# A change to a kernel

A Trainium2 kernel in raw Bass. Each change is traced through the code before it is run; then its result is given, and at the end why.

## The inputs

From the reference program:

~~~python
kernel_name = 'mk_flamingo_gated_d2_seqx_r4_e5d1b3'
~~~

The reference program's inputs, by name, type and shape:

~~~text
x: float32 [8, 100, 256]
ctx_768: float32 [8, 361, 192]
g_xattn: float32 [2]
g_ffn: float32 [2]
L0_xattn_Wq: float32 [256, 256]
L0_xattn_bq: float32 [256]
L0_xattn_Wk: float32 [192, 256]
L0_xattn_bk: float32 [256]
L0_xattn_Wv: float32 [192, 256]
L0_xattn_bv: float32 [256]
L0_xattn_W1: float32 [256, 512]
L0_xattn_b1: float32 [512]
L0_xattn_W2: float32 [512, 256]
L0_xattn_b2: float32 [256]
L0_ffn_w_router: float32 [256, 8]
L0_ffn_w1: float32 [8, 256, 1024]
L0_ffn_b1: float32 [8, 1024]
L0_ffn_w2: float32 [8, 1024, 256]
L0_ffn_b2: float32 [8, 256]
L1_xattn_W_d2v: float32 [256, 192]
L1_xattn_b_d2v: float32 [256]
L1_xattn_W_img: float32 [256, 256]
L1_xattn_b_img: float32 [256]
L1_xattn_W_txt: float32 [256, 256]
L1_xattn_b_txt: float32 [256]
L1_xattn_W_att0: float32 [128, 256]
L1_xattn_b_att0: float32 [128]
L1_xattn_W_att1: float32 [128, 256]
L1_xattn_b_att1: float32 [128]
L1_xattn_W_f1: float32 [1024, 512]
L1_xattn_b_f1: float32 [1024]
L1_xattn_W_f2: float32 [256, 1024]
L1_xattn_b_f2: float32 [256]
L1_ffn_sim_matrix: float32 [256, 16]
L1_ffn_gates: float32 [16]
L1_ffn_q_proj: float32 [16, 256, 128]
L1_ffn_k_proj: float32 [16, 256, 128]
L1_ffn_v_proj: float32 [16, 256, 128]
L1_ffn_o_proj: float32 [16, 128, 256]
~~~

## The kernel

This version passes the check below. Parts that the changes do not touch are left out, as marked.

~~~python
from contextlib import ExitStack
import concourse.bass as bass
import numpy as np
from concourse import mybir
ALU = mybir.AluOpType
ACT = mybir.ActivationFunctionType
AX = mybir.AxisListType
F32 = mybir.dt.float32
BF16 = mybir.dt.bfloat16
I32 = mybir.dt.int32
U32 = mybir.dt.uint32
RMAX = bass.bass_isa.ReduceOp.max
RADD = bass.bass_isa.ReduceOp.add
P = 128
B, N, D = 8, 100, 256
T = B * N
HT = T // 2
M, DT = 361, 192
KC = DT // 2
H, HD = 16, 16
CH = [(0, 121), (121, 121), (242, 119)]
CW = 121
F0 = 512
E0, FE = 8, 1024
KF = FE // P
SLOTS = P
OVER = T // SLOTS
TILES = E0 + OVER
E1, HE = 16, 128
BIT_F = 1024
STAGE = 14004
VW = HD + 1
UNITS = 13
OWN = (0, 3, 6)
MAGIC = 12582912.0
EPS = 1e-5
BIG = 1e30
CONST = {}
_at = 0
for _name, _w in (("ident", P), ("ones", P), ("before", N), ("quadmask", 4), ("lower", E0 * E0),
                  ("bounds", OVER), ("base", E0), ("rev8", E0), ("rev16", E1), ("over", OVER)):
    CONST[_name] = (_at, _at + _w)
    _at += _w
CONST_W = _at
COLS = {"bq": 0, "bk": 2, "b1": 4, "d2v": 8, "img": 10, "att": 12, "txt": 14, "f1": 16, "bv": 24}
COLS_W = 28
ROWS = {"bv": (0, 256), "b2": (256, 512), "att": (512, 768), "f2": (768, 1024),
        "gates": (1024, 1040), "gx": (1040, 1042), "gf": (1042, 1044)}
ROWS_W = 1044
TERN = {}
_at = 0
for _name, _p, _w in (("d2v", KC, 512), ("img", P, 512), ("txt", P, 512), ("att0", P, 256),
                      ("att1", P, 256), ("f1", P, 4096), ("f2", P, 2048)):
    TERN[_name] = (_p, _w, _at)
    _at += _w
TERN_W = _at
TERN_NAMES = list(TERN)
RAW = {}
_at = 0
for _name in ("f1", "f2", "txt", "att0", "att1", "d2v", "img"):
    RAW[_name] = _at
    _at += TERN[_name][1]
def shape_constants():
    c = np.zeros((P, CONST_W), np.float32)
    def put(name, value):
        a, b = CONST[name]
        c[:, a:b][:value.shape[0]] = value
    i = np.arange(P)
    put("ident", np.eye(P, dtype=np.float32))
    put("ones", np.ones((P, P), np.float32))
    put("before", (i[:N, None] < i[None, :N]).astype(np.float32))
    put("quadmask", (i[:, None] % 64 // HD == i[None, :4]).astype(np.float32))
    e = np.arange(E0)
    put("lower", np.tile((e[None, :] < e[:, None]).astype(np.float32).reshape(1, -1), (P, 1)))
    put("bounds", np.tile(np.arange(1, OVER + 1, dtype=np.float32) * SLOTS, (P, 1)))
    put("base", np.tile(e.astype(np.float32) * SLOTS, (P, 1)))
    put("rev8", np.tile((E0 - e).astype(np.float32), (P, 1)))
    put("rev16", np.tile((E1 - np.arange(E1)).astype(np.float32), (P, 1)))
    put("over", np.tile(np.arange(OVER, dtype=np.float32), (P, 1)))
    return c
def flamingo(nc, d):
    ctx = ExitStack()
    with ctx:
        def sb(name, shape, dt=F32):
            return ctx.enter_context(nc.sbuf_tensor(name, shape, dt))
        def sem(name):
            return ctx.enter_context(nc.semaphore(name))
# ... lines 88 to 102 left out
        w_a = sb("w_a", [P, 1552])
# ... lines 104 to 106 left out
        region = sb("region", [P, 11552])
        stage = sb("stage", [P, STAGE])
        banks = ctx.enter_context(nc.psum_tensor("bank", [P, 8, 512], F32))
        psum = [banks[:, i, :] for i in range(8)]
        def const(name, n=P):
            a, b = CONST[name]
            return consts[0:n, a:b]
        ident = const("ident")
        def raw(name):
            p, w, _ = TERN[name]
            return stage[0:p, RAW[name]:RAW[name] + w]
        def weight(name):
            p, w, at = TERN[name]
            return tern[0:p, at:at + w]
        ctx_a = region[:, 0:5776].rearrange("p (k b m) -> p k b m", k=2, b=B)
        qa = region[:, 5776:8664].bitcast(BF16).rearrange("p (k b m) -> p k b m", k=2, b=B)
        qb = region[:, 8664:11552].bitcast(BF16).rearrange("p (k b m) -> p k b m", k=2, b=B)
        kvT_cols = kvT[:, :, :, :].rearrange("p k b m -> p (k b m)")
        kT = kvt_region[:, 0:2 * B * M].rearrange("p (k b m) -> p k b m", k=2, b=B)
        v_all = stage[0:CW, STAGE - 3 * B * H * VW:].rearrange("p (r c h w) -> p r c h w", r=B, c=3, h=H)
        v_b = [v_all[:, B - 1 - b] for b in range(B)]
        xT_cols = xT[:, :, :].rearrange("p k t -> p (k t)")
        qm = [xT_cols[:, u * 8 * N:(u + 1) * 8 * N].rearrange("p (t j n) -> p t j n", t=2, j=4) for u in range(2)]
        probsT = [cols_of[0:CW, a:a + 12 * 4 * N].rearrange("p (c i n) -> p c i n", c=3, i=4)
                  for cols_of, a in ((region, 5776), (kvT_cols, 0))]
        nmT = [kvT_cols[:, 5200 + 200 * u:5400 + 200 * u].bitcast(BF16) for u in range(2)]
        zo = kvT_cols[:, 4800:5200]
        at = [0]
        def cut(n):
            at[0] += n
            return stage[:, at[0] - n:at[0]]
        qT = xn_region[:, 0:2 * T].rearrange("p (k t) -> p k t", k=2)
# ... lines 139 to 148 left out
        at[0] = 6144
# ... lines 150 to 154 left out
        ys = [cut(D) for _ in range(2)]
        y_tok = cut(B * D)[0:N].rearrange("p (b n) -> p b n", b=B)
        at[0] = 0
# ... lines 158 to 166 left out
        at[0] = 0
# ... lines 168 to 173 left out
        def cut_r(n):
            at_r[0] += n
            return region[:, at_r[0] - n:at_r[0]]
# ... lines 177 to 189 left out
        nmax = sb("nmax", [N, 2, H])
        nres = sb("nres", [N, H])
        recip = sb("recip", [N, H])
        ones_bf = sb("ones_bf", [P, CW], BF16)
# ... lines 194 to 220 left out
        S = {n: sem(n) for n in (
            "small_in", "x_in", "raw_in", "ctx_half_in0", "ctx_half_in1", "ffn_in", "w_abs", "w_abs_all", "tern_ready",
            "ln_var", "ln_std", "ln_out", "ln_turned", "xT_ready",
            "max_part", "max_all", "quantised", "layer_mm", "layer_out", "kv_mm", "kv_out",
            "q_mm", "q_out",
            "pv_mm", "o_out",
            "h0_mm", "h0_out", "y0_mm", "x1_done",
            "logit_mm", "logit_a", "logit_e", "onehot_done", "rank_mm", "slot_done", "te_done", "zeroed",
            "scattered", "w1_in0", "w1_in1", "w2_in0", "w2_in1", "xs_in0", "xs_in1", "xs_turned", "xs_out",
            "h_mm", "h_out_a", "h_out_v", "y_mm", "y_out", "y_stored0", "y_stored1", "y_free", "gathered0", "gathered1", "gathered2", "gathered3", "x2_done",
            "txt_mm", "txt_out", "fsum_done", "bs_mm", "bmax", "bexp", "bnorm", "bturned", "bturn_out",
            "bpv_mm", "f_done", "f1_mm", "f1_out", "q1_done", "f2_mm", "h1_scale", "h1_scaled", "x3_done",
            "sq_done", "simsq_done", "simn_mm", "lg_mm", "lg_act", "lg_vec", "w_done", "wT_mm", "wT_out",
            "wT_stored", "w0_mm", "p_in0", "p_in1", "wb_in0", "wb_in1", "xw_done", "qkv_mm", "qkv_out",
            "vt_mm", "vt_out", "ls_mm", "lmax", "lexp", "lnorm", "lturned", "lturn_out", "lpv_mm", "o_ready",
            "o_in0", "o_in1", "wz_in0", "wz_in1", "z_done", "out_mm", "yT_out", "y_turned", "x4_done",
# ... lines 237 to 240 left out
        def add_out(dve, a, b):
            dve.wait_ge(S["bpv_mm"], B * a + b + 1)
            dst = fT[:, :, b * N:(b + 1) * N]
            dve.scalar_tensor_tensor(dst, psum[5 + b % 2][:, None, 0:N].to_broadcast([P, 2, N]), 0.1, dst,
                                     ALU.mult, ALU.add).then_inc(S["f_done"], 1)
        @block.sync
        def _(sp):
            sp.dma_start(w_a[0:KC, 512:1536], d["w_a"][0:KC, 512:1536]).then_inc(S["w_kv_in"], 16)
            for h in range(2):
                sp.dma_start(ctx_a[0:KC, :, 4 * h:4 * h + 4], d["ctxT"][:, :, 4 * h:4 * h + 4])\
                    .then_inc(S[f"ctx_half_in{h}"], 16)
            sp.dma_start(consts[:, :], d["consts"]).then_inc(S["small_in"], 16)
            sp.dma_start(w_a[:, 0:512], d["w_a"][:, 0:512]).then_inc(S["small_in"], 16)
            sp.dma_start(cols[:, 0:24], d["cols"]).then_inc(S["small_in"], 16)
            sp.dma_start(rows[:, :], d["rows"].to_broadcast([P, ROWS_W])).then_inc(S["small_in"], 16)
            sp.dma_start(w_a[:, 1536:1552], d["w_a"][:, 1536:1552]).then_inc(S["small_in"], 16)
            sp.dma_start(sim[:, :, :], d["sim"]).then_inc(S["small_in"], 16)
            for k in range(2):
# ... lines 259 to 265 left out
            def load_expert(u, e):
                sp.dma_start(e_w1[u], d["e_w1"][e]).then_inc(S[f"w1_in{u}"], 16)
            def load_expert_2(u, e):
                sp.dma_start(e_w2[u], d["e_w2"][e]).then_inc(S[f"w2_in{u}"], 16)
            def load_bias(u, e):
                sp.dma_start(e_b1[u], d["e_b1"][e]).then_inc(S[f"w2_in{u}"], 16)
                sp.dma_start(e_b2[u], d["e_b2"][bass.ds(e, 1), :].to_broadcast([P, D])).then_inc(S[f"w2_in{u}"], 16)
# ... lines 273 to 279 left out
            def reload(u, t, e):
                sp.wait_ge(S["h_mm"], t * 2 - 2)
                load_expert(u, e)
                sp.wait_ge(S["y_mm"], t - 1)
                load_expert_2(u, e)
                sp.wait_ge(S["y_out"], t + 1)
                load_bias(u, e)
# ... lines 287 to 294 left out
            def load_weights(u, e):
                sp.dma_start(w_bc[u], d["w_dram"][bass.ds(e, 1), :].to_broadcast([P, T])).then_inc(S[f"wb_in{u}"], 16)
            def load_proj(u, e):
                sp.dma_start(p_w[u], d["p_qkv"][e]).then_inc(S[f"p_in{u}"], 16)
# ... lines 299 to 311 left out
            def load_out(u, e):
                sp.dma_start(w_bc[u], d["w_dram"][bass.ds(e, 1), :].to_broadcast([P, T])).then_inc(S[f"wz_in{u}"], 16)
            def load_out_w(u, e):
                sp.dma_start(o_w[u], d["p_o"][e]).then_inc(S[f"o_in{u}"], 16)
# ... lines 316 to 329 left out
        @block.gpsimd
        def _(pool):
            def reduce_all(n, col, op):
                pool.wait_ge(S["max_part"], n)
                pool.partition_all_reduce(scol[:, col + 1:col + 2], scol[:, col:col + 1], P, op)\
                    .then_inc(S["max_all"], 1)
            pool.sem_inc(S["y_free"], 2)
            pool.memset(zero_tile[:, :], 0.0).then_inc(S["zero_tile_set"], 1)
            reduce_all(1, 0, RMAX)
            pool.wait_ge(S["w_abs"], 1)
            pool.partition_all_reduce(wabs[:, 7:12], wabs[:, 0:5], P, RADD).then_inc(S["w_abs_all"], 1)
            def below(name):
                i, p = TERN_NAMES.index(name), TERN[name][0]
                return pool.tensor_scalar(weight(name), raw(name), ws[0:p, 1, i:i + 1], None, ALU.is_lt)
            def spread_q(b):
                if b >= 2:
                    pool.wait_ge(S["y_mm_a"], UNITS * (b - 1))
                pool.tensor_tensor(qm[b % 2], qT[:, :, None, b * N:(b + 1) * N].to_broadcast([P, 2, 4, N]),
                                   const("quadmask")[:, None, :, None].to_broadcast([P, 2, 4, N]),
                                   ALU.mult).then_inc(S["qm_done"], 1)
            pool.wait_ge(S["q_out"], 4)
            spread_q(0)
            spread_q(1)
            reduce_all(2, 4, RMAX)
            pool.wait_ge(S["large_abs"], 1)
            pool.partition_all_reduce(wabs[:, 12:14], wabs[:, 5:7], P, RADD).then_inc(S["w_abs_all"], 1)
            i, p = TERN_NAMES.index("txt"), TERN["txt"][0]
            below("txt").then_inc(S["pool_step"], 1)
            pool.wait_ge(S["pool_step"], 1)
            pool.tensor_scalar(raw("txt"), raw("txt"), wabs[0:p, i:i + 1], None, ALU.is_gt).then_inc(S["pool_step"], 1)
            pool.wait_ge(S["pool_step"], 2)
            pool.tensor_tensor(weight("txt"), raw("txt"), weight("txt"), ALU.subtract).then_inc(S["txt_ready"], 1)
            spread_q(2)
            pool.wait_ge(S["thresholds"], 1)
            below("f1").then_inc(S["below_done"], 1)
            spread_q(3)
            below("f2").then_inc(S["below_done"], 1)
            for b in range(4, B):
                spread_q(b)
            reduce_all(3, 8, RMAX)
            pool.wait_ge(S["zero_tile_set"], 1)
            for t in range(TILES + 2):
                pool.dma_start(d["x_slots"][t * SLOTS:(t + 1) * SLOTS, :], zero_tile[:, :])\
                    .then_inc(S["zeroed"], 16)
            pool.wait_ge(S["zeroed"], 16 * (TILES + 2))
            pool.wait_ge(S["slot_done"], 1)
            for b in range(B):
# ... lines 377 to 379 left out
            def load_tile(u, t):
                pool.dma_start(xs[u], d["x_slots"][bass.ds(t * SLOTS, SLOTS), :]).then_inc(S[f"xs_in{u}"], 16)
            load_tile(0, 0)
            load_tile(1, 1)
            with pool.Fori(0, TILES // 2) as i:
                for u in range(2):
                    t = i * 2 + u
                    pool.wait_ge(S["xs_turned"], i * 2 + (u + 1))
                    load_tile(u, i * 2 + (u + 2))
                    pool.wait_ge(S["y_out"], i * 2 + (u + 3))
                    pool.dma_start(d["y_slots"][bass.ds(t * SLOTS, SLOTS), :], ys[u])\
                        .then_inc(S[f"y_stored{u}"], 16)
                    pool.wait_ge(S[f"y_stored{u}"], i * 16 + 16)
                    pool.sem_inc(S["y_free"], 1)
            for u in range(2):
                pool.wait_ge(S[f"xs_in{u}"], 16 * (TILES // 2 + 1))
            for b in range(B):
                pool.indirect_dma_start(out=y_tok[:, b, :], out_offset=None, in_=d["y_slots"],
                                        in_offset=bass.IndirectOffsetOnAxis(ap=slot_of[:, b:b + 1], axis=0))\
                    .then_inc(S[f"gathered{b // 2}"], 16)
            reduce_all(4, 12, RMAX)
            reduce_all(5, 16, RMAX)
            reduce_all(6, 20, RMAX)
        @block.vector
        def _(dve):
            steps = [0]
            def link(ins):
                steps[0] += 1
                ins.then_inc(S["dve_step"], 1)
                dve.wait_ge(S["dve_step"], steps[0])
            def token_stats(b):
                return dve.bn_stats(stats[:, b, :], x[:, b, :])
            def layernorm(k, last_stats):
                link(last_stats)
                for b in range(B):
                    ins = dve.bn_aggr(mv[:, b, :], stats[:, b, :])
                link(ins)
                dve.tensor_scalar(var[:, :], mv[:, :, 1], EPS, None, ALU.add).then_inc(S["ln_var"], 1)
                dve.wait_ge(S["ln_std"], k)
                link(dve.reciprocal(rstd[:, :], std[:, :]))
                for b in range(B):
                    dve.tensor_scalar(xn[:, b, :], x[:, b, :], mv[:, b, 0:1], rstd[:, b:b + 1],
                                      ALU.subtract, ALU.mult).then_inc(S["ln_out"], 1)
            def scale_of(n, col, w):
                dve.wait_ge(S["max_all"], n)
                link(dve.tensor_scalar(scol[:, col + 2:col + 3], scol[:, col + 1:col + 2], 1e-8, 1.0 / 127.0,
                                       ALU.max, ALU.mult))
                link(dve.reciprocal(scol[:, col + 3:col + 4], scol[:, col + 2:col + 3]))
                a = TERN_NAMES.index(w[0])
                link(dve.tensor_scalar(scol[:, 40 + a:40 + a + len(w)], ws[:, 0, a:a + len(w)],
                                       scol[:, col + 2:col + 3], None, ALU.mult))
            def quantise(out, src, tmp, col, p=P):
                link(dve.tensor_scalar(tmp, src, scol[0:p, col + 3:col + 4], MAGIC, ALU.mult, ALU.add))
                return dve.tensor_scalar(out, tmp, MAGIC, None, ALU.subtract)
            dve.sem_inc(S["kv_out"], 6)
            dve.sem_inc(S["h_out_v"], 8)
            dve.sem_inc(S["y_out"], 2)
# ... lines 437 to 440 left out
            def ctx_maximum(h):
                dve.wait_ge(S[f"ctx_half_in{h}"], 16)
                return dve.tensor_reduce(umax[0:KC, h:h + 1], ctx_a[0:KC, :, 4 * h:4 * h + 4], AX.XYZ, ALU.max,
                                         apply_absolute_value=True)
# ... lines 445 to 458 left out
            def thresholds(a, b):
                for i, name in list(enumerate(TERN_NAMES))[a:b]:
                    p, w, _ = TERN[name]
                    ins = dve.tensor_scalar(ws[:, 0, i:i + 1], wabs[:, 7 + i:8 + i], 1.0 / (p * w), 1e-5,
                                            ALU.mult, ALU.max)
                link(ins)
                dve.tensor_scalar(ws[:, 1, a:b], ws[:, 0, a:b], -0.5, None, ALU.mult)
                link(dve.tensor_scalar(wabs[:, a:b], ws[:, 0, a:b], 0.5, None, ALU.mult))
            dve.wait_ge(S["w_abs_all"], 1)
            thresholds(0, 5)
            def above(name):
                i, p = TERN_NAMES.index(name), TERN[name][0]
                dve.scalar_tensor_tensor(weight(name), raw(name), wabs[0:p, i:i + 1],
                                         weight(name), ALU.is_gt, ALU.subtract).then_inc(S["tern_ready"], 1)
            def ternarise(*names):
                for name in names:
                    i, p = TERN_NAMES.index(name), TERN[name][0]
                    link(dve.tensor_scalar(weight(name), raw(name), ws[0:p, 1, i:i + 1], None,
                                           ALU.is_lt))
                    above(name)
            ternarise("d2v", "img", "att0", "att1")
            dve.wait_ge(S["tern_ready"], 4)
            dve.memset(v_all[:, :, :, :, HD:VW].rearrange("p r c h w -> p (r c h) w"), 1.0).then_inc(S["v_ones"], 1)
            dve.wait_ge(S["small_in"], 16 * 8)
            dve.tensor_copy(ident_bf[:, :], ident[0:N, 0:N]).then_inc(S["consts_bf"], 1)
            def layer_maxima(stage_n, dst, col):
                with dve.Fori(0, B // 2) as i:
                    for u in range(2):
                        for m in range(2):
                            dve.wait_ge(S["layer_out"], i * 4 + (16 * stage_n + 2 * u + m + 5))
                            dve.tensor_reduce(umax[:, bass.ds(i * 4 + (2 * u + m), 1)],
                                              dst[:, m, i * 2 + u, :], AX.X, ALU.max, apply_absolute_value=True)\
                                .then_inc(S["unit_max"], 1)
                dve.wait_ge(S["unit_max"], 16 * (stage_n + 1))
                dve.tensor_reduce(scol[:, col:col + 1], umax[:, :], AX.X, ALU.max).then_inc(S["max_part"], 1)
# ... lines 494 to 498 left out
            dve.wait_ge(S["w_abs_all"], 2)
            thresholds(5, 7)
            dve.sem_inc(S["thresholds"], 1)
            def score_maxima(b, w):
                for h in range(2):
                    dve.wait_ge(S["x_mm"], 2 * (4 * b + w) + h + 1)
                    dve.tensor_reduce(nmax[:, b % 2, 4 * w + 2 * h:4 * w + 2 * h + 2],
                                      banks[0:N, 2 * h:2 * h + 2, 0:M], AX.X, ALU.max, negate=True)\
                        .then_inc(S["x_max"], 1)
            def split_maxima(b):
                dve.wait_ge(S["x_max"], 8 * (b + 1))
                nm = nmax[:, b % 2, :].rearrange("p (w i) -> p w i", w=4)
                res = nres[:, :].rearrange("p (w i) -> p w i", w=4)
                hi, mid, lo = (nm3[:, b % 2, :, :, z] for z in range(3))
                link(dve.tensor_copy(hi, nm))
                link(dve.tensor_tensor(res, nm, hi, ALU.subtract))
                link(dve.tensor_copy(mid, res))
                dve.tensor_tensor(lo, res, mid, ALU.subtract).then_inc(S["nm_done"], 1)
            def normalise(b):
                dve.wait_ge(S["t_mm"], b + 1)
                sums = psum[7][0:N, :].rearrange("p (h w) -> p h w", h=H)
                link(dve.reciprocal(recip[:, :], sums[:, :, HD]))
                dve.tensor_tensor(tmp256[:, 0, :].rearrange("p (h w) -> p h w", h=H), sums[:, :, 0:HD],
                                  recip[:, :, None].to_broadcast([N, H, HD]), ALU.mult).then_inc(S["on_done"], 1)
            for w in range(4):
                score_maxima(0, w)
# ... lines 525 to 550 left out
            def over_e(t, n=E0):
                return t[:, :, None].to_broadcast([N, B, n])
            def along_b(row, n=E0):
                return row[:, None, :].to_broadcast([N, B, n])
# ... lines 555 to 609 left out
            with dve.Fori(0, TILES // 2) as i:
                for u in range(2):
                    dve.wait_ge(S["h_mm"], i * 4 + (2 * u + 2))
                    dve.wait_ge(S[f"w2_in{u}"], i * 48 + 48)
                    for m in range(4, 8):
                        dve.tensor_scalar(hsT[u][:, m, :], psum[2 * u + 1][:, (m - 4) * P:(m - 3) * P],
                                          e_b1[u][:, m:m + 1], 0.0, ALU.add, ALU.max).then_inc(S["h_out_v"], 1)
                    dve.wait_ge(S["y_mm"], i * 2 + (u + 1))
                    dve.wait_ge(S["y_free"], i * 2 + (u + 1))
                    dve.tensor_tensor(ys[u], psum[4 + u][:, 0:D], e_b2[u], ALU.add).then_inc(S["y_out"], 1)
            for b in range(B + 1):
                if b < B:
                    dve.wait_ge(S[f"gathered{b // 2}"], 32)
                    dve.scalar_tensor_tensor(x[:, b, :], y_tok[:, b, :], top_w[:, b:b + 1], x[:, b, :],
                                             ALU.mult, ALU.add).then_inc(S["x2_done"], 1)
                if b >= 1:
                    dve.wait_ge(S["x2_done"], b)
                    ins = token_stats(b - 1)
            layernorm(3, ins)
# ... lines 629 to 634 left out
            for a in range(2):
# ... lines 636 to 641 left out
                for n in range(B + 4):
                    if n < B:
                        dve.wait_ge(S["bs_mm"], B * a + n + 1)
                        dve.tensor_reduce(nmax[:, 0, n:n + 1], psum[(B * a + n) % 3][0:N, 0:M], AX.X, ALU.max,
                                          negate=True).then_inc(S["bmax"], 1)
                    if 1 <= n <= B:
                        b = n - 1
# ... lines 649 to 705 left out
            def pick(src, out):
                link(dve.tensor_reduce(r_b[:, :], src[:, :, :], AX.X, ALU.max))
                link(dve.tensor_tensor(l_c[:, :, :], src[:, :, :], over_e(r_b, E1), ALU.is_equal))
                link(dve.tensor_tensor(l_c[:, :, :], l_c[:, :, :], along_b(const("rev16", N), E1), ALU.mult))
                link(dve.tensor_reduce(r_b[:, :], l_c[:, :, :], AX.X, ALU.max))
                link(dve.tensor_tensor(out[:, :, :], l_c[:, :, :], over_e(r_b, E1), ALU.is_equal))
# ... lines 712 to 773 left out
        def _(act):
            act.dma_start(x[:, :, :], d["x"].rearrange("b n d -> n b d")).then_inc(S["x_in"], 16)
            for name in TERN_NAMES[:5]:
                act.dma_start(raw(name), d["t_" + name]).then_inc(S["raw_in"], 16)
            act.sem_inc(S["layer_out"], 4)
            act.sem_inc(S["h_out_a"], 8)
            def layernorm(k):
                act.wait_ge(S["ln_var"], k)
                act.activation(std[:, :], var[:, :], ACT.Sqrt).then_inc(S["ln_std"], 1)
                for n in range(4):
                    kk, half = n // 2, n % 2
                    act.wait_ge(S["ln_turned"], 4 * (k - 1) + n + 1)
                    act.copy(xT[:, kk, half * HT:(half + 1) * HT], psum[4 + n][:, 0:HT]).then_inc(S["xT_ready"], 1)
            def context_out(b):
                for m in range(2):
                    act.wait_ge(S["ctx_mm"], 5 * b + m + 1)
                    act.activation(kT[:, m, b, :], psum[(5 * b + m) % 4][:, 0:M], ACT.Identity,
                                   bias=cols[:, 2 + m:3 + m]).then_inc(S["ctx_out"], 1)
                if b == B - 1:
                    act.wait_ge(S["v_ones"], 1)
                for c, (_, rows_c) in enumerate(CH):
                    act.wait_ge(S["ctx_mm"], 5 * b + c + 3)
                    act.copy(v_b[b][0:rows_c, c, :, 0:HD],
                             psum[(5 * b + 2 + c) % 4][0:rows_c, 0:D].rearrange("p (h w) -> p h w", h=H))\
                        .then_inc(S["ctx_out"], 1)
# ... lines 799 to 811 left out
            def layer_out(stage_n, dst, scale_cols, bias, sums=None):
                act.wait_ge(S["quantised"], stage_n + 1)
                with act.Fori(0, B // 2) as i:
                    for u in range(2):
                        for m in range(2):
                            act.wait_ge(S["layer_mm"], i * 4 + (16 * stage_n + 2 * u + m + 1))
                            summed = {} if sums is None else {"accum_out": sums[:, m, bass.ds(i * 2 + u, 1)]}
                            act.activation(dst[:, m, i * 2 + u, :], psum[4 + 2 * u + m][:, 0:M], ACT.Identity,
                                           bias=cols[:, bias + m:bias + m + 1],
                                           scale=scol[:, scale_cols[m]:scale_cols[m] + 1], **summed)\
                                .then_inc(S["layer_out"], 1)
# ... lines 823 to 832 left out
            def heads_out(b):
                act.wait_ge(S["f_mm"], b + 1)
                for k in range(2):
                    act.activation(qT[:, k, b * N:(b + 1) * N], psum[7][:, k * N:(k + 1) * N], ACT.Identity,
                                   bias=cols[:, COLS["bv"] + k:COLS["bv"] + k + 1]).then_inc(S["o_out"], 1)
            for n in range(B + 2):
                if n < B:
                    act.wait_ge(S["y_mm_a"], UNITS * n + 1)
                    act.copy(nmT[n % 2], psum[4 + UNITS * n % 3][:, 0:200].bitcast(BF16)).then_inc(S["y_out_a"], 1)
                for u in range(12):
                    if u == 2 and n >= 2:
                        heads_out(n - 2)
                    if u == 8 and 1 <= n <= B:
                        act.wait_ge(S["pv_mm"], n)
                        act.copy(zo, psum[7][:, 0:4 * N]).then_inc(S["zo_out"], 1)
                    if n < B:
                        c, i = u // 4, u % 4
                        rows_c, y = CH[c][1], UNITS * n + 1 + u
                        act.wait_ge(S["y_mm_a"], y + 1)
                        act.activation(probsT[n % 2][0:rows_c, c, i, :], psum[4 + y % 3][0:rows_c, 0:4 * N], ACT.Exp)\
                            .then_inc(S["y_out_a"], 1)
            for n in range(8):
                m, half = n // 2, n % 2
                act.wait_ge(S["h0_mm"], n + 1)
                act.activation(h0T[:, m, half * HT:(half + 1) * HT], psum[4 + n % 4][:, 0:HT], ACT.Relu,
                               bias=cols[:, 4 + m:5 + m]).then_inc(S["h0_out"], 1)
            layernorm(2)
            act.wait_ge(S["logit_a"], 1)
            act.activation(l_a[:, :, 0:E0], l_a[:, :, 0:E0], ACT.Exp).then_inc(S["logit_e"], 1)
            def turn_tile(u, value):
                act.wait_ge(S["xs_turned"], value)
                act.copy(xsT[u], psum[6 + u][:, 0:D].rearrange("p (k s) -> p k s", k=2)).then_inc(S["xs_out"], 1)
            layer_out(2, kvT, (43, 44), COLS["att"])
            turn_tile(0, 1)
            with act.Fori(0, TILES // 2) as i:
                for u in range(2):
                    act.wait_ge(S["h_mm"], i * 4 + (2 * u + 1))
                    act.wait_ge(S[f"w2_in{u}"], i * 48 + 48)
                    for m in range(4):
                        act.activation(hsT[u][:, m, :], psum[2 * u][:, m * P:(m + 1) * P], ACT.Relu,
                                       bias=e_b1[u][:, m:m + 1]).then_inc(S["h_out_a"], 1)
                    turn_tile(1 - u, i * 2 + (u + 2))
            layernorm(3)
            act.wait_ge(S["quantised"], 4)
            for n in range(4):
                m, half = n // 2, n % 2
                act.wait_ge(S["txt_mm"], n + 1)
                act.activation(fT[:, m, half * HT:(half + 1) * HT], psum[n][:, 0:HT], ACT.Identity,
                               bias=cols[:, 14 + m:15 + m], scale=scol[:, 42:43]).then_inc(S["txt_out"], 1)
            for a in range(2):
                for n in range(B + 3):
                    if n >= 3:
                        b = n - 3
                        act.wait_ge(S["bturned"], B * a + b + 1)
                        if B * a + b >= 2:
                            act.wait_ge(S["bpv_mm"], B * a + b - 1)
                        act.copy(bprobsT[b % 2], psum[3 + b % 2][0:CW, 0:3 * N]).then_inc(S["bturn_out"], 1)
                    if n < B:
                        b, slot = n, (B * a + n) % 3
# ... lines 892 to 897 left out
            for n in range(16):
                m, half = n // 2, n % 2
                act.wait_ge(S["f1_mm"], n + 1)
                act.activation(h1T[:, m, half * HT:(half + 1) * HT], psum[4 + n % 4][:, 0:HT], ACT.Relu,
                               bias=cols[:, 16 + m:17 + m], scale=scol[:, 45:46]).then_inc(S["f1_out"], 1)
            act.activation(sig[:, :], rows[0:N, 1024:1040], ACT.Exp, scale=-1.0).then_inc(S["lg_act"], 1)
            act.wait_ge(S["h1_scale"], 1)
            for m in range(8):
# ... lines 906 to 936 left out
        def _(pe):
            pe.sem_inc(S["qkv_mm"], 2)
            pe.sem_inc(S["out_mm"], 2)
            def turn_tokens(k):
                for n in range(4):
                    kk, half = n // 2, n % 2
                    for g in range(4):
                        b = 4 * half + g
                        pe.wait_ge(S["ln_out"], B * (k - 1) + b + 1)
                        ins = pe.transpose(psum[4 + n][:, g * N:(g + 1) * N], xn[:, b, kk * P:(kk + 1) * P],
                                           ident[0:N, 0:N])
                    ins.then_inc(S["ln_turned"], 1)
            def layer(bank, w, src, halves, kk, start=True, stop=True):
                for k in range(kk):
                    ins = pe.matmul(bank, w(k), src(k), start=start and k == 0, stop=stop and k == kk - 1)
                return ins
# ... lines 953 to 976 left out
            for b in range(2, 5):
                project_context(b)
            def context_layer(stage_n, w, src, values=False):
                pe.wait_ge(S["quantised"], stage_n + 1)
                with pe.Fori(0, B // 2) as i:
                    for u in range(2):
                        for m in range(2):
                            pe.wait_ge(S["layer_out"], i * 4 + (16 * stage_n + 2 * u + m + 1))
                            for k in range(2):
                                ins = pe.matmul(psum[4 + 2 * u + m][:, 0:M], w(k, m), src[:, k, i * 2 + u, :],
                                                start=k == 0, stop=k == 1)
                            ins.then_inc(S["layer_mm"], 1)
                        for c, (c0, rows_c) in enumerate(CH if values else ()):
                            pe.wait_ge(S["kv_out"], i * 12 + (6 * u + 2 * c + 2))
# ... lines 991 to 994 left out
            def ternary(name, n):
                w = weight(name).rearrange("p (k n) -> p k n", n=n)
                return w
# ... lines 998 to 1002 left out
            context_layer(0, lambda k, m: wd[:, k, m * P:(m + 1) * P], qa[0:KC])
            for b in range(5, B):
                project_context(b)
            def score_wave(b, w):
                t, par = w // 2, w % 2
                if w == 0:
                    pe.wait_ge(S["qm_done"], b + 1)
                for i in range(4):
                    if 4 * b + w > 0 and i % 2 == 0:
                        pe.wait_ge(S["x_max"], 2 * (4 * b + w - 1) + i // 2 + 1)
                    at_i = slice(32 * i, 32 * i + 32)
                    ins = pe.matmul(psum[i][0:N, 0:M], qm[b % 2][at_i, t, 2 * (i % 2) + par, :], kT[at_i, t, b, :],
                                    start=True, stop=True)
                    if i % 2 == 1:
                        ins.then_inc(S["x_mm"], 1)
            def turn_maxima(b):
                y = UNITS * b
                if y >= 3:
                    pe.wait_ge(S["y_out_a"], y - 2)
                pe.wait_ge(S["nm_done"], b + 1)
                bank = psum[4 + y % 3][:, 0:200].bitcast(BF16)
                for w in range(4):
                    ins = pe.transpose(bank[:, w * N:(w + 1) * N],
                                       nm3[:, b % 2, w].rearrange("p i z -> p (i z)"), ident_bf[:, :])
                ins.then_inc(S["y_mm_a"], 1)
            def score_unit(b, u):
                c, i = u // 4, u % 4
                (c0, rows_c), y = CH[c], UNITS * b + 1 + u
                if y >= 3:
                    pe.wait_ge(S["y_out_a"], y - 2)
                if u == 0:
                    pe.wait_ge(S["y_out_a"], UNITS * b + 1)
                for t in range(2):
                    bank = psum[4 + y % 3][0:rows_c, t * 2 * N:(t + 1) * 2 * N]
                    at_i = slice(32 * i, 32 * i + 32)
                    pe.matmul(bank, kT[at_i, t, b, c0:c0 + rows_c],
                              qm[b % 2][at_i, t, 2 * (i % 2):2 * (i % 2) + 2, :].rearrange("p j n -> p (j n)"),
                              start=True, stop=False)
                    ins = pe.matmul(bank, ones_bf[32 * i:32 * i + 3, 0:rows_c],
                                    nmT[b % 2][32 * i:32 * i + 3, t * 2 * N:(t + 1) * 2 * N], start=False, stop=True)
                ins.then_inc(S["y_mm_a"], 1)
            def values(b, w):
                t, par = w // 2, w % 2
                if w == 0:
                    pe.wait_ge(S["y_out_a"], UNITS * (b + 1))
                    if b >= 1:
                        pe.wait_ge(S["o_out"], 2 * b)
                for c, (_, rows_c) in enumerate(CH):
                    for i in range(4):
                        ins = pe.matmul(psum[7][32 * i:32 * i + VW, w * N:(w + 1) * N],
                                        v_b[b][0:rows_c, c, 8 * t + 2 * i + par, :],
                                        probsT[b % 2][0:rows_c, c, i, w * N:(w + 1) * N], start=c == 0, stop=c == 2)
                if w == 3:
                    ins.then_inc(S["pv_mm"], 1)
            def turn_values(b):
                pe.wait_ge(S["zo_out"], b + 1)
                heads = psum[7][0:N, :].rearrange("p (t i r z) -> p t r i z", t=2, i=4, r=2)
                for w in range(4):
                    ins = pe.transpose(heads[:, w // 2, w % 2], zo[:, w * N:(w + 1) * N], ident)
                ins.then_inc(S["t_mm"], 1)
            def turn_heads(b):
                pe.wait_ge(S["on_done"], b + 1)
                for k in range(2):
                    ins = pe.transpose(psum[7][:, k * N:(k + 1) * N], tmp256[:, 0, k * P:(k + 1) * P],
                                       ident[0:N, 0:N])
                ins.then_inc(S["f_mm"], 1)
# ... lines 1069 to 1127 left out
            def turn_tile(u):
                for k in range(2):
                    ins = pe.transpose(psum[6 + u][:, k * P:(k + 1) * P], xs[u][:, k * P:(k + 1) * P], ident)
                ins.then_inc(S["xs_turned"], 1)
# ... lines 1132 to 1240 left out
            def project(i, u, first, last):
                pe.wait_ge(S[f"p_in{u}"], i * 16 + 16)
                pe.wait_ge(S["xw_done"], i * 2 + (u + 1))
                for j in range(3):
                    for k in range(2):
                        for half in range(2):
                            ins = pe.matmul(psum[2 * j + half][:, 0:HT], p_w[u][:, k, j * HE:(j + 1) * HE],
                                            x_w[u][:, k, half * HT:(half + 1) * HT],
                                            start=first and k == 0, stop=last and k == 1)
                ins.then_inc(S["qkv_mm"], 1)
# ... lines 1251 to 1284 left out
            def project_out(i, u, first, last):
                pe.wait_ge(S[f"o_in{u}"], i * 16 + 16)
                pe.wait_ge(S["z_done"], i * 2 + (u + 1))
                for m in range(2):
                    for half in range(2):
                        ins = pe.matmul(psum[2 * m + half][:, 0:HT], o_w[u][:, m * P:(m + 1) * P],
                                        z_w[u][:, half * HT:(half + 1) * HT], start=first, stop=last)
                ins.then_inc(S["out_mm"], 1)
# ... lines 1293 to 1307 left out
def kernel(x, ctx_768, g_xattn, g_ffn, **w):
    import concourse.bacc as bacc
    from concourse.bass_utils import run_bass_kernel_spmd
    def cut_k(a, p):
        return np.ascontiguousarray(a.reshape(-1, p, a.shape[-1]).swapaxes(0, 1))
# ... lines 1313 to 1320 left out
    w_a = np.zeros((P, 1552), f)
# ... lines 1322 to 1353 left out
    dram = {k: nc.dram_tensor("in_" + k, v.shape, mybir.dt.from_np(v.dtype), kind="ExternalInput").ap()
            for k, v in arrays.items()}
    dram["x_slots"] = nc.dram_tensor("x_slots", ((TILES + 2) * SLOTS, D), F32).ap()
    dram["y_slots"] = nc.dram_tensor("y_slots", (TILES * SLOTS, D), F32).ap()
    dram["w_dram"] = nc.dram_tensor("w_dram", (E1, T), F32).ap()
    dram["out"] = nc.dram_tensor("out", (B, N, D), F32, kind="ExternalOutput").ap()
# ... lines 1360 to 1363 left out
~~~

## The check

Each version is built for the chip and then run in the instruction-level simulator with its race detector on. The run must end, and the outputs must be finite and agree with the reference within bounds. A version can fail by a data race, a semaphore race, a deadlock, NaN or inf, wrong values, a read of memory that it has not written, or a refusal by the build. The simulator fills memory that was never written with NaN and refuses most reads of bytes that still belong to an earlier tile.

## Change 1, to the kernel above

~~~diff
--- before.py
+++ after.py
@@ -37,7 +37,7 @@
 BIG = 1e30
 CONST = {}
 _at = 0
-for _name, _w in (("ident", P), ("ones", P), ("before", N), ("quadmask", 4), ("lower", E0 * E0),
+for _name, _w in (("ident", P), ("ones", P), ("before", N), ("headmask", 8), ("lower", E0 * E0),
                   ("bounds", OVER), ("base", E0), ("rev8", E0), ("rev16", E1), ("over", OVER)):
     CONST[_name] = (_at, _at + _w)
     _at += _w
@@ -69,7 +69,7 @@
     put("ident", np.eye(P, dtype=np.float32))
     put("ones", np.ones((P, P), np.float32))
     put("before", (i[:N, None] < i[None, :N]).astype(np.float32))
-    put("quadmask", (i[:, None] % 64 // HD == i[None, :4]).astype(np.float32))
+    put("headmask", (i[:, None] // HD == i[None, :8]).astype(np.float32))
     e = np.arange(E0)
     put("lower", np.tile((e[None, :] < e[:, None]).astype(np.float32).reshape(1, -1), (P, 1)))
     put("bounds", np.tile(np.arange(1, OVER + 1, dtype=np.float32) * SLOTS, (P, 1)))
@@ -126,8 +126,9 @@
         v_all = stage[0:CW, STAGE - 3 * B * H * VW:].rearrange("p (r c h w) -> p r c h w", r=B, c=3, h=H)
         v_b = [v_all[:, B - 1 - b] for b in range(B)]
         xT_cols = xT[:, :, :].rearrange("p k t -> p (k t)")
-        qm = [xT_cols[:, u * 8 * N:(u + 1) * 8 * N].rearrange("p (t j n) -> p t j n", t=2, j=4) for u in range(2)]
-        probsT = [cols_of[0:CW, a:a + 12 * 4 * N].rearrange("p (c i n) -> p c i n", c=3, i=4)
+        qm = [[cols_of[:, a:a + 8 * N].rearrange("p (j n) -> p j n", j=8) for cols_of, a in pair]
+              for pair in (((xT_cols, 0), (xT_cols, 8 * N)), ((w_a, 0), (region, 10576)))]
+        probsT = [cols_of[0:CW, a:a + 12 * 4 * N].rearrange("p (c g j n) -> p c g j n", c=3, g=4, j=4)
                   for cols_of, a in ((region, 5776), (kvT_cols, 0))]
         nmT = [kvT_cols[:, 5200 + 200 * u:5400 + 200 * u].bitcast(BF16) for u in range(2)]
         zo = kvT_cols[:, 4800:5200]
@@ -227,7 +228,7 @@
             "h0_mm", "h0_out", "y0_mm", "x1_done",
             "logit_mm", "logit_a", "logit_e", "onehot_done", "rank_mm", "slot_done", "te_done", "zeroed",
             "scattered", "w1_in0", "w1_in1", "w2_in0", "w2_in1", "xs_in0", "xs_in1", "xs_turned", "xs_out",
-            "h_mm", "h_out_a", "h_out_v", "y_mm", "y_out", "y_stored0", "y_stored1", "y_free", "gathered0", "gathered1", "gathered2", "gathered3", "x2_done",
+            "h_mm", "h_out_a", "h_out_v", "y_mm", "y_out", "y_stored0", "y_stored1", "gathered0", "gathered1", "gathered2", "gathered3", "x2_done",
             "txt_mm", "txt_out", "fsum_done", "bs_mm", "bmax", "bexp", "bnorm", "bturned", "bturn_out",
             "bpv_mm", "f_done", "f1_mm", "f1_out", "q1_done", "f2_mm", "h1_scale", "h1_scaled", "x3_done",
             "sq_done", "simsq_done", "simn_mm", "lg_mm", "lg_act", "lg_vec", "w_done", "wT_mm", "wT_out",
@@ -333,7 +334,6 @@
                 pool.wait_ge(S["max_part"], n)
                 pool.partition_all_reduce(scol[:, col + 1:col + 2], scol[:, col:col + 1], P, op)\
                     .then_inc(S["max_all"], 1)
-            pool.sem_inc(S["y_free"], 2)
             pool.memset(zero_tile[:, :], 0.0).then_inc(S["zero_tile_set"], 1)
             reduce_all(1, 0, RMAX)
             pool.wait_ge(S["w_abs"], 1)
@@ -344,12 +344,15 @@
             def spread_q(b):
                 if b >= 2:
                     pool.wait_ge(S["y_mm_a"], UNITS * (b - 1))
-                pool.tensor_tensor(qm[b % 2], qT[:, :, None, b * N:(b + 1) * N].to_broadcast([P, 2, 4, N]),
-                                   const("quadmask")[:, None, :, None].to_broadcast([P, 2, 4, N]),
-                                   ALU.mult).then_inc(S["qm_done"], 1)
+                if b == 1:
+                    pool.wait_ge(S["ctx_mm"], 5 * B)
+                    pool.wait_ge(S["layer_mm"], 32)
+                for t in range(2):
+                    pool.tensor_tensor(qm[b % 2][t], qT[:, t, None, b * N:(b + 1) * N].to_broadcast([P, 8, N]),
+                                       const("headmask")[:, :, None].to_broadcast([P, 8, N]),
+                                       ALU.mult).then_inc(S["qm_done"], 1)
             pool.wait_ge(S["q_out"], 4)
             spread_q(0)
-            spread_q(1)
             reduce_all(2, 4, RMAX)
             pool.wait_ge(S["large_abs"], 1)
             pool.partition_all_reduce(wabs[:, 12:14], wabs[:, 5:7], P, RADD).then_inc(S["w_abs_all"], 1)
@@ -359,8 +362,9 @@
             pool.tensor_scalar(raw("txt"), raw("txt"), wabs[0:p, i:i + 1], None, ALU.is_gt).then_inc(S["pool_step"], 1)
             pool.wait_ge(S["pool_step"], 2)
             pool.tensor_tensor(weight("txt"), raw("txt"), weight("txt"), ALU.subtract).then_inc(S["txt_ready"], 1)
+            spread_q(1)
+            pool.wait_ge(S["thresholds"], 1)
             spread_q(2)
-            pool.wait_ge(S["thresholds"], 1)
             below("f1").then_inc(S["below_done"], 1)
             spread_q(3)
             below("f2").then_inc(S["below_done"], 1)
@@ -383,16 +387,11 @@
             load_tile(1, 1)
             with pool.Fori(0, TILES // 2) as i:
                 for u in range(2):
-                    t = i * 2 + u
                     pool.wait_ge(S["xs_turned"], i * 2 + (u + 1))
                     load_tile(u, i * 2 + (u + 2))
-                    pool.wait_ge(S["y_out"], i * 2 + (u + 3))
-                    pool.dma_start(d["y_slots"][bass.ds(t * SLOTS, SLOTS), :], ys[u])\
-                        .then_inc(S[f"y_stored{u}"], 16)
-                    pool.wait_ge(S[f"y_stored{u}"], i * 16 + 16)
-                    pool.sem_inc(S["y_free"], 1)
             for u in range(2):
                 pool.wait_ge(S[f"xs_in{u}"], 16 * (TILES // 2 + 1))
+                pool.wait_ge(S[f"y_stored{u}"], 16 * (TILES // 2 + 1))
             for b in range(B):
                 pool.indirect_dma_start(out=y_tok[:, b, :], out_offset=None, in_=d["y_slots"],
                                         in_offset=bass.IndirectOffsetOnAxis(ap=slot_of[:, b:b + 1], axis=0))\
@@ -615,7 +614,7 @@
                         dve.tensor_scalar(hsT[u][:, m, :], psum[2 * u + 1][:, (m - 4) * P:(m - 3) * P],
                                           e_b1[u][:, m:m + 1], 0.0, ALU.add, ALU.max).then_inc(S["h_out_v"], 1)
                     dve.wait_ge(S["y_mm"], i * 2 + (u + 1))
-                    dve.wait_ge(S["y_free"], i * 2 + (u + 1))
+                    dve.wait_ge(S[f"y_stored{u}"], i * 16 + 16)
                     dve.tensor_tensor(ys[u], psum[4 + u][:, 0:D], e_b2[u], ALU.add).then_inc(S["y_out"], 1)
             for b in range(B + 1):
                 if b < B:
@@ -777,6 +776,8 @@
                 act.dma_start(raw(name), d["t_" + name]).then_inc(S["raw_in"], 16)
             act.sem_inc(S["layer_out"], 4)
             act.sem_inc(S["h_out_a"], 8)
+            for u in range(2):
+                act.sem_inc(S[f"y_stored{u}"], 16)
             def layernorm(k):
                 act.wait_ge(S["ln_var"], k)
                 act.activation(std[:, :], var[:, :], ACT.Sqrt).then_inc(S["ln_std"], 1)
@@ -846,11 +847,11 @@
                         act.wait_ge(S["pv_mm"], n)
                         act.copy(zo, psum[7][:, 0:4 * N]).then_inc(S["zo_out"], 1)
                     if n < B:
-                        c, i = u // 4, u % 4
+                        c, g = u // 4, u % 4
                         rows_c, y = CH[c][1], UNITS * n + 1 + u
                         act.wait_ge(S["y_mm_a"], y + 1)
-                        act.activation(probsT[n % 2][0:rows_c, c, i, :], psum[4 + y % 3][0:rows_c, 0:4 * N], ACT.Exp)\
-                            .then_inc(S["y_out_a"], 1)
+                        act.activation(probsT[n % 2][0:rows_c, c, g].rearrange("p j n -> p (j n)"),
+                                       psum[4 + y % 3][0:rows_c, 0:4 * N], ACT.Exp).then_inc(S["y_out_a"], 1)
             for n in range(8):
                 m, half = n // 2, n % 2
                 act.wait_ge(S["h0_mm"], n + 1)
@@ -872,6 +873,9 @@
                         act.activation(hsT[u][:, m, :], psum[2 * u][:, m * P:(m + 1) * P], ACT.Relu,
                                        bias=e_b1[u][:, m:m + 1]).then_inc(S["h_out_a"], 1)
                     turn_tile(1 - u, i * 2 + (u + 2))
+                    act.wait_ge(S["y_out"], i * 2 + (u + 3))
+                    act.dma_start(d["y_slots"][bass.ds((i * 2 + u) * SLOTS, SLOTS), :], ys[u])\
+                        .then_inc(S[f"y_stored{u}"], 16)
             layernorm(3)
             act.wait_ge(S["quantised"], 4)
             for n in range(4):
@@ -1006,12 +1010,12 @@
             def score_wave(b, w):
                 t, par = w // 2, w % 2
                 if w == 0:
-                    pe.wait_ge(S["qm_done"], b + 1)
+                    pe.wait_ge(S["qm_done"], 2 * b + 2)
                 for i in range(4):
                     if 4 * b + w > 0 and i % 2 == 0:
                         pe.wait_ge(S["x_max"], 2 * (4 * b + w - 1) + i // 2 + 1)
                     at_i = slice(32 * i, 32 * i + 32)
-                    ins = pe.matmul(psum[i][0:N, 0:M], qm[b % 2][at_i, t, 2 * (i % 2) + par, :], kT[at_i, t, b, :],
+                    ins = pe.matmul(psum[i][0:N, 0:M], qm[b % 2][t][at_i, 2 * i + par, :], kT[at_i, t, b, :],
                                     start=True, stop=True)
                     if i % 2 == 1:
                         ins.then_inc(S["x_mm"], 1)
@@ -1026,19 +1030,18 @@
                                        nm3[:, b % 2, w].rearrange("p i z -> p (i z)"), ident_bf[:, :])
                 ins.then_inc(S["y_mm_a"], 1)
             def score_unit(b, u):
-                c, i = u // 4, u % 4
+                c, t, g = u // 4, u // 2 % 2, u % 2
                 (c0, rows_c), y = CH[c], UNITS * b + 1 + u
                 if y >= 3:
                     pe.wait_ge(S["y_out_a"], y - 2)
                 if u == 0:
                     pe.wait_ge(S["y_out_a"], UNITS * b + 1)
-                for t in range(2):
-                    bank = psum[4 + y % 3][0:rows_c, t * 2 * N:(t + 1) * 2 * N]
-                    at_i = slice(32 * i, 32 * i + 32)
-                    pe.matmul(bank, kT[at_i, t, b, c0:c0 + rows_c],
-                              qm[b % 2][at_i, t, 2 * (i % 2):2 * (i % 2) + 2, :].rearrange("p j n -> p (j n)"),
-                              start=True, stop=False)
-                    ins = pe.matmul(bank, ones_bf[32 * i:32 * i + 3, 0:rows_c],
+                bank = psum[4 + y % 3][0:rows_c, 0:4 * N]
+                pe.matmul(bank, kT[:, t, b, c0:c0 + rows_c],
+                          qm[b % 2][t][:, 4 * g:4 * g + 4, :].rearrange("p j n -> p (j n)"), start=True, stop=False)
+                for half in range(2):
+                    i = 2 * g + half
+                    ins = pe.matmul(bank[:, half * 2 * N:(half + 1) * 2 * N], ones_bf[32 * i:32 * i + 3, 0:rows_c],
                                     nmT[b % 2][32 * i:32 * i + 3, t * 2 * N:(t + 1) * 2 * N], start=False, stop=True)
                 ins.then_inc(S["y_mm_a"], 1)
             def values(b, w):
@@ -1051,7 +1054,8 @@
                     for i in range(4):
                         ins = pe.matmul(psum[7][32 * i:32 * i + VW, w * N:(w + 1) * N],
                                         v_b[b][0:rows_c, c, 8 * t + 2 * i + par, :],
-                                        probsT[b % 2][0:rows_c, c, i, w * N:(w + 1) * N], start=c == 0, stop=c == 2)
+                                        probsT[b % 2][0:rows_c, c, 2 * t + i // 2, 2 * (i % 2) + par, :],
+                                        start=c == 0, stop=c == 2)
                 if w == 3:
                     ins.then_inc(S["pv_mm"], 1)
             def turn_values(b):
~~~

### Trace

1. Hunks in order.
   - `quadmask` (4 columns) becomes `headmask` (8).
   - `qm` becomes four 800-column pieces: two in `xT_cols`, `w_a[0:800]`, and `region[10576:11376]`.
   - `probsT` is indexed (c, g, j, n).
   - `y_free` goes away: its name, its initial 2, its increments and DVE's wait.
   - Pool `spread_q` issues two instructions per b, with new waits for b == 1. `spread_q(1)` moves behind the txt work and the thresholds wait moves ahead of `spread_q(2)`.
   - Pool drops the `y_slots` stores and gains a final `y_stored` wait. DVE waits on `y_stored{u}`.
   - ACT seeds `y_stored{u}` with 16 and issues the stores. ACT's Exp output is reindexed.
   - PE: `qm_done` threshold 2b+2, a K=128 `score_unit`, and reindexed `values`.

2. Mask. Partition p belongs to local head p//16, eight per t. `score_wave` takes rows 32i..32i+31, heads 2i and 2i+1, and column `2 * i + par`. For i=3, par=1: column 7, rows 112..127 nonzero. Consts grow by 16 bytes per partition. Outputs and inputs of `spread_q` are SBUF and fp32, so Pool may touch them.

3. Unit indexing. `score_unit` uses t = u//2%2 and g = u%2, while ACT stores at u%4 = 2t+g. `values` reads `2 * t + i // 2`, `2 * (i % 2) + par`. For t=1, i=3, par=0: slot 3, j=2, local head 4+2=6, and v head 8+6=14. That equals `8 * t + 2 * i + par`.

4. Maxima. `nmT` columns are w*N with w = 2t+par, rows 32i..32i+2. Unit (t, g), half 1 uses i=2g+1 and columns t*200..t*200+199, for heads 4g+2 and 4g+3. The bank's columns 200..399 hold exactly j=2,3 of that group. Both halves are covered and each sums three bf16 parts.

5. Accumulation flags. The first matmul writes 400 columns with `start=True`. Output rows are 121 or 119, so all four quadrants are cleared and then set. Both ones-matmuls have `start=False` and add. 400 fp32 fit the 512 of a bank. No second group opens in that bank until `y_out_a` reaches y-2, that is, until ACT has read unit y-3.

6. Can the two ones-matmuls collide? They read stationary rows 64g.. and 64g+32.., two different 32-row strips, and write disjoint columns of one bank on the same quadrants. Before, one unit stayed on one strip. The Trainium skill's PSUM page says two TensorE writes from different row tiles of one tiling mode into one bank × quadrant raise a collision on silicon, and that software must keep them apart. Nothing here waits between them. They are on one engine's queue, and the TensorE page says matmuls start and end in program order, which does not remove overlap. This stays an open risk: a real hardware hazard, while whether the race detector compares two accesses of one engine by row tile is not shown.

7. Who owns the new `qm` memory? `w_a[0:512]` arrives under `small_in`. Its size, 2 × 256, fits the query weight, consumed before `q_out` 4, though that reader is left out. `w_a[512:800]` lies in the context weights. `pool.wait_ge(S["ctx_mm"], 5 * B)` asks for 40, and `context_out` shows five increments per b over eight b, so the last `project_context` has read them. No second load of `w_a` is printed; left-out lines could hold one.

8. `region[10576:11376]` lies in `qb` (8664..11552). `probsT[0]` ends at 5776+4800 = 10576, so the two only touch. Stages 0 and 1 give 16 `layer_mm` each, so 32 marks both finished. A `values=True` stage would read its source after its last `layer_mm`. That call is left out, but `context_out` already supplies cross-attention keys and values, and the `kv_out` count suits the later stage. The stage 2 quantisation needs `reduce_all(3, 8, RMAX)`, which follows every `spread_q` in Pool's order; its exact destination and wait are left out.

9. Reuse by b. `spread_q(2)` waits `y_mm_a` 13, unit 11 of b=0, after b=0's waves and units in PE order. `spread_q(3)` waits 26, and `spread_q(7)` waits 78, covering b=5. Counts: b=0 gives `qm_done` 2, b=1 gives 4, b=7 gives 16, matching `2 * b + 2`. Each wait includes both Pool instructions.

10. Does the late `spread_q(1)` block? It needs `layer_mm` 32, which needs `reduce_all(2, 4, RMAX)`, now ahead of it. ACT's attention loop contains no `layer_out`, and `layer_out(2)` comes after it, so `layer_out(1)` belongs to the earlier left-out lines. ACT must therefore finish stage 1 before copying `nmT`. PE would deadlock only if it asked for b=1 queries before stage 1; that call order is left out. The thresholds increment precedes DVE's first `score_maxima`, so moving that wait adds no cycle.

11. Store handshake. TILES = 8+6 = 14, seven trips. Trip 0: DVE waits 16, the seed, writes `ys[0]`, and `y_out` becomes 3. ACT's wait is `i * 2 + (u + 3)` = 3. The DMA lifts `y_stored0` to 32, which trip 1 awaits. Trip 3 waits 64 = 16+48. Trip 6 waits 112 = 16+96; the last DMA gives 128, and Pool waits 16*8 = 128 before gathering. Per u only one DMA is in flight, so no partial count can satisfy another wait.

12. The DMA page also advises a semaphore at 0 on first DMA use, yet ACT seeds 16. The seed precedes ACT's own stores in program order, and no store is issued before DVE has passed its first wait. The arithmetic is unambiguous; a builder restriction on mixed sources is not shown.

13. Could ACT's new wait form a cycle? Before waiting for tile t's `y_out`, ACT has issued `h_out_a` for t and turned t+1. DVE then needs `y_mm`, which needs both halves of `hsT`. If PE computes h of t+1 first, its `xsT` is ready and the other bank pair was drained at t-1. Pool's loads now need only `xs_turned`, and `xs[u]` is refilled after its turn. At the end, ACT's last `turn_tile` is the padded tile 14, as before.

14. Weighing. Values, counts and reuse agree throughout. The riskiest new access is Pool's write of `qm[1]` over the context weights and `qb`, closed by the `ctx_mm` 40 and `layer_mm` 32 waits. The remaining doubt is the row-tile sharing in step 6, which would surface as a PSUM bank conflict if checked within TensorE. In the simulator a pass is somewhat more likely than that.

Verdict before the run: it passes the check (chance of passing: 62 in 100).

### Result

The version failed with a data race.

~~~text
PsumBankConflict: PSUM bank conflict (core 0): PE WRITE(bank) and the earlier PE WRITE(bank) both use PSUM bank 5, partitions 0-31, and nothing orders them: the earlier instruction is PE instruction #194 and engine PE is only synchronized with PE instructions through #192. PSUM collision: two Tensor Engine matmuls from different row tiles (stationary operands at SBUF partitions 0 and 32, tiling mode 32x128) write the same PSUM bank quadrant (partitions 0-120 and 0-120) without ordering. The PE array runs different row tiles of one tiling mode concurrently; on trn2 this is NRT error 1004 (PSUM_COLLISION) at 4 or more fp32 columns per matmul and silently wrong sums at 1-2 columns.
Prior Instruction I-2985 :  PE Matmult out=[dt.float32@bank_set+2560:[[4096, 121], [1, 200]]] in=[dt.bfloat16@kvT_set+10400:[[11552, 3], [1, 200]], dt.bfloat16@ones_bf_set:[[121, 3], [1, 121]]] start_tensor_calc=False stop_tensor_calc=True tile_size=(32, 128) tile_position=(0, 0) 
Current Instruction I-2986 :  PE Matmult out=[dt.float32@bank_set+2760:[[4096, 121], [1, 200]]] in=[dt.bfloat16@kvT_set+380064:[[11552, 3], [1, 200]], dt.bfloat16@ones_bf_set+3872:[[121, 3], [1, 121]]] start_tensor_calc=False stop_tensor_calc=True tile_size=(32, 128) tile_position=(32, 0)  update:S[y_mm_a]++1
~~~

## Trying a fix

Step 6 found it: I-2985 (tile_position (0, 0)) and I-2986 ((32, 0)) are `half` 0 and 1 in `score_unit`, both in bank 5, with PE synchronized only through #192. A completion wait between the halves keeps the wide matmul and assumes nothing about rows between `nmT` strips.

~~~diff
--- before.py
+++ after.py
@@ -229,5 +229,5 @@
             "logit_mm", "logit_a", "logit_e", "onehot_done", "rank_mm", "slot_done", "te_done", "zeroed",
             "scattered", "w1_in0", "w1_in1", "w2_in0", "w2_in1", "xs_in0", "xs_in1", "xs_turned", "xs_out",
-            "h_mm", "h_out_a", "h_out_v", "y_mm", "y_out", "y_stored0", "y_stored1", "gathered0", "gathered1", "gathered2", "gathered3", "x2_done",
+            "h_mm", "h_out_a", "h_out_v", "y_mm", "y_out", "y_stored0", "y_stored1", "ones_mm", "gathered0", "gathered1", "gathered2", "gathered3", "x2_done",
             "txt_mm", "txt_out", "fsum_done", "bs_mm", "bmax", "bexp", "bnorm", "bturned", "bturn_out",
             "bpv_mm", "f_done", "f1_mm", "f1_out", "q1_done", "f2_mm", "h1_scale", "h1_scaled", "x3_done",
@@ -1042,4 +1042,7 @@
                 for half in range(2):
                     i = 2 * g + half
+                    if half == 1:
+                        ins.then_inc(S["ones_mm"], 1)
+                        pe.wait_ge(S["ones_mm"], 12 * b + u + 1)
                     ins = pe.matmul(bank[:, half * 2 * N:(half + 1) * 2 * N], ones_bf[32 * i:32 * i + 3, 0:rows_c],
                                     nmT[b % 2][32 * i:32 * i + 3, t * 2 * N:(t + 1) * 2 * N], start=False, stop=True)
~~~

Half 1 now starts only after half 0 has completed. Twelve units per b make the threshold 12 * b + u + 1, ending at 96, provided the left-out calls keep unit order. `ones_mm` takes the place of the removed `y_free`, so the semaphore total returns to the passing kernel's. The wait depends only on a matmul already queued. Left-out readers of `w_a` or `qb`, or the seeded `y_stored` semaphores, could still show a hidden fault. Chance of passing: 83 in 100.

The patched version stopped with an error in the simulator.

~~~text
RuntimeError: I-2987: start=False matmul into bank outside an open accumulation group in that PSUM bank (none started, already stopped, or the data belongs to another group): missing start=True?
~~~

### A second try, on top of the first

The row-tile conflict is gone and a second fault that it hid now shows. In `score_unit` the wide matmul opens one group over 400 columns with `start=True, stop=False`. Change 1 then runs two ones-matmuls into it, both with `start=False, stop=True`. Half 0 therefore ends the group, and half 1, the added wait behind it, is likely I-2987: a `start=False` matmul in a bank whose group has already stopped. The old code opened a fresh group for each `t`, so its stop on every ones-matmul was right. The repair has to leave the group open through half 0 and stop it once, at half 1. Giving half 1 `start=True` would overwrite its scores instead of adding. The printed loops in `layer`, `values` and `project` already stop only at the last term.

~~~diff
--- before.py
+++ after.py
@@ -1046,5 +1046,6 @@
                         pe.wait_ge(S["ones_mm"], 12 * b + u + 1)
                     ins = pe.matmul(bank[:, half * 2 * N:(half + 1) * 2 * N], ones_bf[32 * i:32 * i + 3, 0:rows_c],
-                                    nmT[b % 2][32 * i:32 * i + 3, t * 2 * N:(t + 1) * 2 * N], start=False, stop=True)
+                                    nmT[b % 2][32 * i:32 * i + 3, t * 2 * N:(t + 1) * 2 * N],
+                                    start=False, stop=half == 1)
                 ins.then_inc(S["y_mm_a"], 1)
             def values(b, w):
~~~

Each unit is now one group: the 400-column start, half 0 open, half 1 stopping it, then ACT's read through `y_mm_a`. The `ones_mm` wait and its counts stay. A model that closes only the 200 columns of the stopping matmul might object to ACT's read, but the message speaks of one group in the bank. Later parts, such as the stores, have still not been reached. Chance of passing: 79 in 100.

The patched version passed the check.

The patch cures both faults. The conflict was gone after the first try, and the full check passed after the second, though it was not run on a chip. The pass also clears the reuse of `w_a` and `qb` and the seeded stores in the simulator. The `ones_mm` wait gives up the overlap of a unit's two ones-matmuls and adds one semaphore. The stop hunk was run only together with that wait. The patch keeps the seed of 16 in `y_stored0` and `y_stored1`, so the advice named in step 12, a semaphore at 0 on first DMA use, is still not followed, and the simulator's pass does not settle that for a chip.

## Why change 1 failed

The deciding rule is in the Trainium skill's PSUM page: two TensorE writes from different row tiles of one tiling mode into one bank and quadrant collide when nothing orders them, here at disjoint columns too. At 200 columns a chip would be harmed as well (not run). Before the change, a unit kept one `i` for both `t`, so its two ones-matmuls shared a row strip.

The second rule is the simulator's, as its message puts it for this kernel's matmuls: here a `start=False` matmul needs an open accumulation group in its bank, and `stop=True` closes it. The PSUM page says that on trn2 `last_mm` has no observable effect, so this early stop by itself would not change a chip's sums.

The trace in hindsight. Step 6 found the pair: "Before, one unit stayed on one strip" and "Nothing here waits between them." It then left the matter open because "whether the race detector compares two accesses of one engine by row tile is not shown", and step 14 forecast a pass. A hazard present in every unit, with no wait between its two matmuls, should have carried the verdict to a failure. Step 14 also named Pool's write of `qm[1]` as the riskiest new access, where the pair of step 6 was the one with nothing ordering it. Step 6 was right that start and end in program order does not remove overlap.

Step 5 followed the `start` flags but passed over the two `stop=True` flags in one 400-column group. Its arithmetic holds for the chip's accumulation bits, yet the simulator refused the second matmul once the conflict no longer came first. The first try kept those flags too, and its forecast looked for a hidden fault elsewhere. The `stop=True` inside `for half in range(2)` was printed all along.

The recounted numbers of steps 3, 4, 9 and 11 hold: slot 3 with j=2, thresholds 13 and 78, and 128 for the last store. The patched version bears out the reuse in steps 7 and 8 as far as the check reaches.

To carry over. When a matmul accumulation is regrouped, list the stationary operand's start partition and the start and stop flags for every matmul that writes one PSUM bank and quadrant. Two writes there from different row tiles of one tiling mode with neither a wait nor an explicit drain between them are a collision even on the one TensorE queue and at disjoint columns. A group that one wide matmul opens should be stopped once, by its last matmul.
